# A change to a kernel

A Trainium2 kernel in raw Bass. Each change is traced through the code before it is run; then its result is given, and at the end why.

## The inputs

From the reference program:

~~~python
kernel_name = 'mk_seq_postln_d1_jaxref_r8_7ab0b0'
_drawn_inputs = setup_inputs
def setup_inputs(seed: int=0):
    np.random.seed(seed)
    _w = jnp.asarray
    def _L0_attn_setup():
        import jax, jax.numpy as jnp
        import numpy as np
        import math
        HIDDEN = 128
        HEADS = 16
        HEAD = HIDDEN // HEADS
        B, N = (2, 256)
        NEG_INF = -10000.0
        key = jax.random.key(seed)
        k1, k2, k3, k4, k5 = jax.random.split(key, 5)
        s = 1.0 / math.sqrt(HIDDEN)
        return {'encodings': jax.random.normal(k1, (B, N, HIDDEN), dtype=jnp.float32), 'attn_w': jax.random.uniform(k2, (3 * HIDDEN, HIDDEN), minval=-s, maxval=s, dtype=jnp.float32), 'attn_b': jax.random.uniform(k3, (3 * HIDDEN,), minval=-s, maxval=s, dtype=jnp.float32), 'out_w': jax.random.uniform(k4, (HIDDEN, HIDDEN), minval=-s, maxval=s, dtype=jnp.float32), 'out_b': jax.random.uniform(k5, (HIDDEN,), minval=-s, maxval=s, dtype=jnp.float32)}
    _L0_attn_in = _L0_attn_setup()
    def _L0_ffn_setup():
        import jax, jax.numpy as jnp
        import numpy as np
        INT8_MAX = 127.0
        def _absmax_scale(x, axes):
            amax = jnp.max(jnp.abs(x), axis=axes, keepdims=True)
            return jnp.maximum(amax, 1e-12) / INT8_MAX
        key = jax.random.key(seed)
        k1, k2 = jax.random.split(key)
        lhs = jax.random.normal(k1, (4, 1024, 128), dtype=jnp.float32)
        rhs = jax.random.normal(k2, (128, 128), dtype=jnp.float32)
        return {'lhs': lhs, 'rhs': rhs}
    _L0_ffn_in = _L0_ffn_setup()
    _d = {'L0_attn_encodings': _L0_attn_in['encodings'], 'L0_attn_attn_w': _L0_attn_in['attn_w'], 'L0_attn_attn_b': _L0_attn_in['attn_b'], 'L0_attn_out_w': _L0_attn_in['out_w'], 'L0_attn_out_b': _L0_attn_in['out_b'], 'L0_ffn_rhs': _L0_ffn_in['rhs']}
    _x0 = _d['L0_attn_encodings']
    _d['L0_attn_encodings'] = jax.random.normal(jax.random.fold_in(jax.random.key(seed), 1), (16, 256, 128), dtype=_x0.dtype)
    del _x0
    return _d
def setup_inputs(seed=0):
    import zlib
    import numpy as np
    out = dict(_drawn_inputs(seed))
    spreads = {}
    factors = {}
    for name, (base, spread) in spreads.items():
        noise = np.random.default_rng([zlib.crc32(name.encode()), seed]).standard_normal(out[name].shape)
        drawn = base * np.exp(spread * noise) if base else spread * noise
        out[name] = jnp.asarray(drawn.astype(out[name].dtype))
    for name, factor in factors.items():
        out[name] = (out[name] * factor).astype(out[name].dtype)
    return out
~~~

## The kernel

This version passes the check below. Parts that the changes do not touch are left out, as marked.

~~~python
import concourse.bass as bass
from concourse import mybir
from contextlib import ExitStack
F32 = mybir.dt.float32
BF16 = mybir.dt.bfloat16
ACT = mybir.ActivationFunctionType
ALU = mybir.AluOpType
AX = mybir.AxisListType
NBATCH, TOK, DIM = 16, 256, 128
HEADS, HD = 16, 8
PAIRS = HEADS // 2
TILES = TOK // 128
KB = 64
PARTS = 3
Q_PART = (1, 0, 0, 2, 1, 0)
K_PART = (0, 0, 1, 0, 1, 2)
PART_SLOTS = (2, 1, 0, 0, 0, 0, 1, 2)
RUNS = ((1, 0), (4, 5))
assert all(PART_SLOTS[RUNS[w][r // 3] + r % 3] == part[r] for w, part in enumerate((Q_PART, K_PART)) for r in range(6))
NPROD = len(Q_PART)
ROWS = HD * NPROD
SHIFT_ROW = 124
DEPTH = SHIFT_ROW + 4
WARM = 10
QK_RING, XT_RING, RING = 4, 4, 3
SCALE = float(HD) ** -0.5
MASKED = -1e30
MAGIC = 12582912.0
INT8_MAX = 127.0
EPS = 1e-5
UNITS = [(b * KB, 4 * g + o, n) for g in range(2)
         for b, n in ((0, 2), (1, 2), (2, 4), (3, 4)) for o in range(0, 4, n)]
NU = len(UNITS)
HALF = NU // 2
PV_GROUPS = [(0, 1), (2, 3), (4,), (5,), (6, 7), (8, 9), (10,), (11,)]
NPV = len(PV_GROUPS)
PV_OF_UNIT = {u: n for n, us in enumerate(PV_GROUPS) for u in us}
MAX_BANKS, EXP_BANKS = 2, 3
def real(b):
    return 0 <= b < NBATCH
def phases(phase, before={}):
    for b in range(-3, NBATCH + 3):
        if b in before:
            before[b]()
        phase(b)
def max_unit(b, u):
    return (b + 1, u + HALF) if u < HALF else (b + 2, u - HALF)
def build_program(nc, x, xt, wqkv_t, bqkv, wo_t, bo, rhs_t, out):
    ctx = ExitStack()
    with ctx:
        def sb(name, shape, dt=F32):
            return ctx.enter_context(nc.sbuf_tensor(name, shape, dt))
        def ps(name, shape, dt=F32):
            return ctx.enter_context(nc.psum_tensor(name, shape, dt))
        def sem(name):
            return ctx.enter_context(nc.semaphore(name))
# ... lines 57 to 73 left out
        minus_half = sb("minus_half", [128, TILES])
        warm = sb("warm", [128, 512], BF16)
        table_taken = sb("table_taken", [128, 1])
        ones_b = sb("ones_b", [2, TOK], BF16)
        x_in = [sb(f"x_in{i}", [128, TILES, DIM]) for i in range(RING)]
        xt_in = [sb(f"xt_in{i}", [128, TOK]) for i in range(XT_RING)]
        qk_f = sb("qk_f", [128, 2, TOK])
        qk_rest = sb("qk_rest", [128, 2, TOK])
        qk_parts = sb("qk_parts", [128, len(PART_SLOTS), TOK], BF16)
        part = [qk_parts[:, 2 - n:6 + n:3 + 2 * n, :] for n in range(PARTS)]
        first_again = qk_parts[:, 3:5, :]
        q_move = [sb(f"q_move{i}", [128, PAIRS, TOK], BF16) for i in range(QK_RING)]
        k_stat = [sb(f"k_stat{i}", [128, PAIRS, 2, TOK], BF16) for i in range(QK_RING)]
        v_stat = [sb(f"v_stat{i}", [128, 4, PAIRS, 32]) for i in range(RING)]
# ... lines 88 to 107 left out
        image = [[nc.dram_tensor(f"image{w}{i}", (128, NPROD, TOK), BF16, kind="Internal").ap()
# ... lines 109 to 118 left out
        pool_setup = sem("pool_setup")
        dve_setup = sem("dve_setup")
        pe_setup = sem("pe_setup")
        rows_set = sem("rows_set")
        warm_zeroed = sem("warm_zeroed")
        warmed = sem("warmed")
        ones_loaded = sem("ones_loaded")
        x_loaded = [sem(f"x_loaded{i}") for i in range(RING)]
        xt_loaded = [sem(f"xt_loaded{i}") for i in range(XT_RING)]
        image_written = [sem(f"image_written{i}") for i in range(QK_RING)]
# ... lines 129 to 143 left out
        shift_made = signal("shift_made", 3)
        qk_proj = signal("qk_proj")
        qk_out = signal("qk_out", 4)
        qk_split = signal("qk_split", 4)
# ... lines 148 to 151 left out
        normed = signal("normed", 2)
# ... lines 153 to 156 left out
        y_made = signal("y_made", 5)
        rstd_made = signal("rstd_made", 4)
# ... lines 159 to 169 left out
        def wait(eng, sig, b, n=None):
            if real(b):
                eng.wait_ge(sig[1], per[sig[0]] * b + (per[sig[0]] if n is None else n))
        def wait_ring(eng, sems, b, each, n=1):
            if real(b):
                eng.wait_ge(sems[b % len(sems)], 16 * (each * (b // len(sems)) + n))
        def tiles_of(bank, u):
            key, _, n = UNITS[u]
            e = TOK - key
            return bank[:, 0:n * e].rearrange("k (p q) -> k p q", q=e)
        POOL_FIRST = 8 + 2 + (QK_RING - 1) + (QK_RING - 2)
        POOL_SETUP = POOL_FIRST + 3 * RING
        DVE_SETUP = 10
        block = ctx.enter_context(nc.Block())
        @block.sync
        def _(sp):
            sp.dma_start(xt_in[0][:, :], xt[0]).then_inc(xt_loaded[0], 16)
            sp.dma_start(wqkv[:, :, :], wqkv_t).then_inc(w_in, 16)
            sp.dma_start(bias[:, :], bqkv).then_inc(bias_in, 16)
            sp.dma_start(wo[:, :], wo_t).then_inc(wo_in, 16)
            sp.dma_start(bo_all[:, :], bo.rearrange("(a n) -> a n", a=1).to_broadcast([128, DIM])).then_inc(wo_in, 16)
            sp.dma_start(rhst[:, :], rhs_t).then_inc(rhs_in, 16)
            sp.dma_start(xt_in[1][:, :], xt[1]).then_inc(xt_loaded[1], 16)
            def load_xt(b):
                if not real(b) or b < 2:
                    return
                wait(sp, v_proj, b - XT_RING)
                sp.dma_start(xt_in[b % XT_RING][:, :], xt[b]).then_inc(xt_loaded[b % XT_RING], 16)
            def load_x(b):
                if not real(b):
                    return
                wait(sp, xb_made, b - RING)
                sp.dma_start(x_in[b % RING][:, :, :],
                             x[b].rearrange("(t p) d -> p t d", p=128)).then_inc(x_loaded[b % RING], 16)
            def write_image(b, half):
                if not real(b):
                    return
                wait(sp, qk_split, b, 3 + half)
                if half == 0:
                    wait_ring(sp, qk_loaded, b - QK_RING, 4, 4)
                for w in range(2):
                    at = RUNS[w][half]
                    sp.dma_start(image[w][b % QK_RING][:, 3 * half:3 * half + 3, :],
                                 qk_parts[:, at:at + 3, :]).then_inc(image_written[b % QK_RING], 16)
            def read_image(b):
                if not real(b):
                    return
                wait_ring(sp, image_written, b, 4, 4)
                wait(sp, exp_scores, b - QK_RING)
                slot = b % QK_RING
                for s in range(2):
                    rows = slice(s * ROWS, (s + 1) * ROWS)
                    q = image[0][slot].rearrange("(p s i) r q -> s (i r) p q", s=2, i=HD)
                    k = image[1][slot].rearrange("(p s i) r q -> s (i r) p q", s=2, i=HD)
                    sp.dma_start(q_move[slot][rows, :, :], q[s]).then_inc(qk_loaded[slot], 16)
                    sp.dma_start(k_stat[slot][rows, :, s, :], k[s]).then_inc(qk_loaded[slot], 16)
            def load_shift(b):
                if not real(b):
                    return
                wait(sp, shift_made, b)
                wait(sp, exp_scores, b - QK_RING)
                for part in range(2):
                    row = SHIFT_ROW + 2 * part
                    sp.dma_start(q_move[b % QK_RING][row:row + 2, :, :].rearrange("s p (c q) -> s (p c) q", q=32),
                                 shift[:, part, :]).then_inc(shift_loaded, 16)
            def store(b):
                if not real(b):
                    return
                wait(sp, o_made, b)
                sp.dma_start(out[b].rearrange("(t p) d -> p t d", p=128), o[:, :, :]).then_inc(stored, 16)
            def rows_stand():
                sp.wait_ge(rows_set, 3)
                load_ones((0, 1))
                sp.wait_ge(pool_setup, 1)
            def last_rows_stand():
                sp.wait_ge(pool_setup, POOL_FIRST)
                load_ones(range(2, QK_RING))
            def load_ones(slots):
                for i in slots:
                    for s in range(2):
                        for row in (SHIFT_ROW + s, SHIFT_ROW + 2 + s):
                            sp.dma_start(k_stat[i][row:row + 1, :, s, :],
                                         ones_b[0:1, :].unsqueeze(1).to_broadcast([1, PAIRS, TOK])).then_inc(ones_loaded, 16)
            def phase(b):
                load_xt(b + 4)
                load_x(b)
                write_image(b + 3, 0)
                store(b - 3)
                write_image(b + 3, 1)
                load_shift(b + 1)
                read_image(b + 3)
            phases(phase, {-3: rows_stand, -2: last_rows_stand})
            sp.wait_ge(stored, 16 * NBATCH)
        @block.gpsimd
        def _(pool):
            done = [0]
            def step(ins):
                done[0] += 1
                ins.then_inc(pool_setup, 1)
                pool.wait_ge(pool_setup, done[0])
            step(pool.memset(q_move[0][:, :, :].bitcast(F32), 0.0))
            step(pool.memset(ident[:, :], 0.0))
# ... lines 272 to 279 left out
                m = causal[64 * half:64 * half + 64, :]
                step(pool.affine_select(out=m, in_=m, compare_op=ALU.is_gt, fill=0.0,
                                        base=0, pattern=[[-1, KB]], channel_multiplier=1))
            for i in range(1, QK_RING):
                step(pool.memset(q_move[i][:, :, :].bitcast(F32), 0.0))
            for i in range(2, QK_RING):
                step(pool.memset(k_stat[i][:, :, :, :].bitcast(F32), 0.0))
            assert done[0] == POOL_FIRST, done[0]
            def rest_of_setup():
                for i in range(RING):
                    step(pool.memset(v_stat[i][:, :, :, :], 0.0))
                for i in range(RING):
                    step(pool.memset(v_stat[i][0:64, :, :, HD:HD + 1], 1.0))
                    step(pool.memset(v_stat[i][64:128, :, :, 16 + HD:16 + HD + 1], 1.0))
                assert done[0] == POOL_SETUP, done[0]
            def split(b, last):
                if not real(b) or b == 0:
                    return
                if not last:
                    wait(pool, qk_out, b)
                    pool.tensor_tensor(qk_rest[:, :, :], qk_f[:, :, :], part[0],
                                       ALU.subtract).then_inc(qk_split[1], 1)
                else:
                    wait(pool, qk_split, b, 3)
                    pool.tensor_tensor(part[2], qk_rest[:, :, :], part[1],
                                       ALU.subtract).then_inc(qk_split[1], 1)
            def add_bias(b):
                if not real(b):
                    return
                wait_ring(pool, x_loaded, b, 1)
                wait(pool, y_made, b - 1, 1)
                pool.tensor_tensor(xb[:, :, :], x_in[b % RING][:, :, :],
                                   bo_sum[:, :].unsqueeze(1).to_broadcast([128, TILES, DIM]),
                                   ALU.add).then_inc(xb_made[1], 1)
            def norm_factors(b, n, have, made):
                if not real(b):
                    return
                t, m = rstd[n], moments[n]
                wait(pool, have, b)
                pool.tensor_scalar(t[:, 0, :], m[:, :, 1], EPS, 1.0, ALU.add, ALU.mult).then_inc(made[1], 1)
                wait(pool, made, b, 1)
                pool.tensor_tensor(t[:, 0, :], t[:, 0, :], minus_half[:, :], ALU.pow).then_inc(made[1], 1)
                wait(pool, made, b, 2)
                pool.tensor_tensor(t[:, 1, :], m[:, :, 0], t[:, 0, :], ALU.mult).then_inc(made[1], 1)
                wait(pool, made, b, 3)
                pool.tensor_scalar(t[:, 1, :], t[:, 1, :], -1.0, 0.0, ALU.mult, ALU.add).then_inc(made[1], 1)
            def add_residual(b):
                if not real(b):
                    return
                wait(pool, ffn_scaled, b)
                wait(pool, o_made, b - 1)
                pool.tensor_tensor(r[:, :, :], ffn[:, :, :], z[b % RING][:, :, :], ALU.add).then_inc(r_made[1], 1)
            def sum_stands():
                pool.wait_ge(dve_setup, DVE_SETUP)
            def phase(b):
                add_residual(b - 3)
                split(b + 3, False)
                norm_factors(b - 3, 1, r_stats, rstd2_made)
                split(b + 3, True)
                add_bias(b - 1)
                norm_factors(b - 1, 0, y_made, rstd_made)
            phases(phase, {-2: rest_of_setup, 1: sum_stands})
        @block.scalar
        def _(act):
            def exponentials(b, u):
                if not real(b):
                    return
                key, p0, n = UNITS[u]
                cols = n * (TOK - key)
                wait(act, pv_done, b - 1, PV_OF_UNIT[u] + 1)
                wait(act, exp_scores, b, u + 1)
                act.activation(probs[u][:, 0:cols], exp_bank[u % EXP_BANKS][:, 0:cols], ACT.Exp,
                               scale=SCALE).then_inc(exp_done[1], 1)
            def qk_from_psum(b, w):
                if not real(b):
                    return
                if w == 0:
                    wait(act, qk_proj, b)
                    wait(act, qk_split, b - 1)
                    wait_ring(act, image_written, b - 1, 4, 4)
                src = bank_b[:, w * TOK:(w + 1) * TOK]
                for dst in (part[0][:, w, :], qk_f[:, w, :]):
                    if w == 1:
                        src = bank_b[:, TOK:2 * TOK].rearrange("c (b k) -> c b k", b=4)
                        dst = dst.rearrange("c (k b) -> c b k", b=4)
                    act.activation(dst, src, ACT.Identity, bias=bias[:, w:w + 1]).then_inc(qk_out[1], 1)
            def v_from_psum(b):
                if not real(b):
                    return
                wait(act, v_proj, b)
                wait(act, pv_done, b - RING)
                for s in range(2):
                    half = slice(64 * s, 64 * s + 64)
                    src = bank_a[half, 0:TOK].rearrange("k (b p i) -> k b p i", b=4, i=HD)
                    act.activation(v_stat[b % RING][half, :, :, 16 * s:16 * s + HD], src, ACT.Copy).then_inc(v_out[1], 1)
            def pv_from_psum(b):
                if not real(b):
                    return
                wait(act, pv_done, b)
                wait(act, pv_turned, b - 1)
                act.activation(heads_t[:, :, :], pv_bank[:, :, :], ACT.Copy).then_inc(pv_out[1], 1)
# ... lines 381 to 386 left out
            def norm1(b):
                if not real(b):
                    return
                wait(act, rstd_made, b)
                for t in range(TILES):
                    act.activation(z[b % RING][:, t, :], y[:, t, :], ACT.Identity, bias=rstd[0][:, 1, t:t + 1],
                                   scale=rstd[0][:, 0, t:t + 1]).then_inc(z_made[1], 1)
            def round_z(b):
                if not real(b):
                    return
                wait(act, zscale_made, b)
                wait(act, zq_turned, b - 1)
                for t in range(TILES):
                    act.activation(zq[:, t, :], z[b % RING][:, t, :], ACT.Copy, bias=MAGIC,
                                   scale=zscale[:, 2, t:t + 1]).then_inc(zq_made[1], 1)
            def zq_from_psum(b):
                if not real(b):
                    return
                wait(act, zq_turned, b)
                wait(act, ffn_done, b - 1)
                act.activation(zq_t[:, :], bank_a[:, 0:TOK], ACT.Copy, bias=-MAGIC).then_inc(zq_out[1], 1)
            def norm2(b):
                if not real(b):
                    return
                wait(act, rstd2_made, b)
                if real(b - 1):
                    act.wait_ge(stored, 16 * b)
                for t in range(TILES):
                    act.activation(o[:, t, :], r[:, t, :], ACT.Identity, bias=rstd[1][:, 1, t:t + 1],
                                   scale=rstd[1][:, 0, t:t + 1]).then_inc(o_made[1], 1)
            act.wait_ge(warm_zeroed, 1)
            act.activation(table_taken[:, :], warm[:, 0:1], ACT.Exp).then_inc(warmed, 1)
            act.wait_ge(bias_in, 16)
            def v_columns_stand():
                act.wait_ge(pool_setup, POOL_SETUP)
            def phase(b):
                for u in range(NU):
                    exponentials(b, u)
                    if u == 1:
                        qk_from_psum(b + 3, 0)
                    if u == 2:
                        qk_from_psum(b + 3, 1)
                    if u == 3:
                        pv_from_psum(b - 1)
                    if u == 4:
                        norm1(b - 2)
                    if u == 5:
                        v_from_psum(b + 1)
                    if u == 6:
                        norm2(b - 3)
                    if u == 7:
                        heads_from_psum(b - 1)
                    if u == 9:
                        round_z(b - 2)
                    if u == 11:
                        zq_from_psum(b - 2)
            phases(phase, {-1: v_columns_stand})
        @block.vector
        def _(dve):
            def step(ins, n):
                ins.then_inc(dve_setup, 1)
                dve.wait_ge(dve_setup, n)
            dve.memset(warm[:, :].bitcast(F32), 0.0).then_inc(warm_zeroed, 1)
            dve.memset(ones_b[:, :], 1.0).then_inc(rows_set, 1)
            for i in range(2):
                dve.memset(k_stat[i][:, :, :, :].bitcast(F32), 0.0).then_inc(rows_set, 1)
            dve.memset(part_max[:, :, :], MASKED).then_inc(rows_set, 1)
            dve.wait_ge(rows_set, 4)
            def rhs_scales():
                dve.wait_ge(pool_setup, 10)
                dve.wait_ge(bias_in, 16)
                step(dve.tensor_scalar(bv_all[:, :], ones[:, :], bias[:, 2:3], None, ALU.mult), 1)
                dve.wait_ge(rhs_in, 16)
                step(dve.tensor_reduce(rcol[:, 0:1], rhst[:, :], op=ALU.max, axis=AX.X, apply_absolute_value=True), 2)
                step(dve.tensor_scalar(rcol[:, 1:2], rcol[:, 0:1], 1e-12, 1.0 / INT8_MAX, ALU.max, ALU.mult), 3)
                step(dve.reciprocal(rcol[:, 2:3], rcol[:, 1:2]), 4)
# ... lines 463 to 473 left out
            def maxima(b, u):
                if not real(b):
                    return
                key, p0, n = UNITS[u]
                blk = key // KB
                o32 = part_max[:, blk, :].rearrange("k (p c) -> k p c", c=8)[:, p0:p0 + n, 2 * blk:8]
                wait(dve, max_scores, b, u + 1)
                if u == 0:
                    wait(dve, max_joined, b - 1)
                dve.tensor_reduce(o32, max_bank[u % MAX_BANKS][:, 0:n * (TOK - key)].rearrange("k (c q) -> k c q", q=32),
                                  op=ALU.max, axis=AX.X, apply_transpose=True).then_inc(max_read[1], 1)
            def join_maxima(b):
                if not real(b):
# ... lines 487 to 490 left out
                                  op=ALU.max, axis=AX.X).then_inc(max_joined[1], 1)
            def second_part(b):
                if real(b):
                    wait(dve, qk_split, b, 1)
                    dve.tensor_copy(part[1], qk_rest[:, :, :]).then_inc(qk_split[1], 1)
                    dve.tensor_copy(first_again, part[0]).then_inc(qk_split[1], 1)
            def make_shift(b, step):
                if not real(b):
                    return
                if step == 0:
                    wait(dve, max_turned, b)
                    dve.tensor_reduce(bank_b[:, 64:96], bank_b[:, 0:64].rearrange("c (w q) -> c q w", w=2),
                                      op=ALU.max, axis=AX.X, negate=True).then_inc(shift_made[1], 1)
                elif step == 1:
                    wait(dve, shift_made, b, 1)
                    if b > 0:
                        dve.wait_ge(shift_loaded, 32 * b)
                    dve.tensor_copy(shift[:, 0, :], bank_b[:, 64:96]).then_inc(shift_made[1], 1)
                else:
                    wait(dve, shift_made, b, 2)
                    dve.tensor_tensor(shift[:, 1, :], bank_b[:, 64:96], shift[:, 0, :],
                                      ALU.subtract).then_inc(shift_made[1], 1)
            def normalise(b, step):
                if not real(b):
                    return
                cols = bank_b[:, :].rearrange("q (h c) -> q h c", c=16)
                if step == 0:
                    wait(dve, pv_turned, b)
                    dve.reciprocal(rden[:, :], cols[:, :, HD]).then_inc(normed[1], 1)
                else:
                    wait(dve, normed, b, 1)
                    wait(dve, heads_turned, b - 1)
                    dve.tensor_tensor(heads[:, :, :].rearrange("q t (h i) -> q (t h) i", i=HD), cols[:, :, 0:HD],
                                      rden[:, :].unsqueeze(2).to_broadcast([128, 32, HD]),
                                      ALU.mult).then_inc(normed[1], 1)
# ... lines 526 to 543 left out
            def scales(b, step):
                if not real(b):
                    return
                if step == 0:
                    wait(dve, z_made, b)
                    wait(dve, zq_made, b - 1)
                    wait(dve, ffn_scaled, b - 1)
                    dve.tensor_reduce(zscale[:, 0, :], z[b % RING][:, :, :], op=ALU.max, axis=AX.X,
                                      apply_absolute_value=True).then_inc(zscale_made[1], 1)
                elif step == 1:
                    wait(dve, zscale_made, b, 1)
                    dve.tensor_scalar(zscale[:, 1, :], zscale[:, 0, :], 1e-12, 1.0 / INT8_MAX, ALU.max,
                                      ALU.mult).then_inc(zscale_made[1], 1)
                else:
                    wait(dve, zscale_made, b, 2)
                    dve.reciprocal(zscale[:, 2, :], zscale[:, 1, :]).then_inc(zscale_made[1], 1)
# ... lines 560 to 568 left out
            def second_stats(b, step):
                if not real(b):
                    return
                if step == 0:
                    wait(dve, r_made, b)
                    for t in range(TILES):
                        dve.bn_stats(stats[1][:, t, :], r[:, t, :]).then_inc(r_stats[1], 1)
                else:
                    wait(dve, r_stats, b, 2)
                    wait(dve, rstd2_made, b - 1)
                    for t in range(TILES):
                        dve.bn_aggr(moments[1][:, t, :], stats[1][:, t, :]).then_inc(r_stats[1], 1)
            def phase(b):
                for u in range(NU):
                    if u == HALF:
                        join_maxima(b + 1)
                    maxima(*max_unit(b, u))
                    if u == 0 and b == -2:
                        second_part(b + 3)
                    if u == 1:
                        scale_ffn(b - 3)
                    if u == 3:
                        second_stats(b - 3, 0)
                    if u == 4:
                        second_stats(b - 3, 1)
                    if u == 5:
                        normalise(b - 1, 0)
                        scales(b - 2, 0)
                        normalise(b - 1, 1)
                    if u == 6:
                        scales(b - 2, 1)
                        if b >= -1:
                            second_part(b + 3)
                    if u == 7:
                        make_shift(b + 1, 0)
                        scales(b - 2, 2)
                        make_shift(b + 1, 1)
                    if u == 8:
                        make_shift(b + 1, 2)
                    if u == 9:
                        first_sum(b - 1, 0)
                    if u == 10:
                        first_sum(b - 1, 1)
                    if u == 11:
                        first_sum(b - 1, 2)
            first = 0
            rhs_scales()
            wait(dve, qk_out, first)
            dve.tensor_tensor(qk_rest[:, :, :], qk_f[:, :, :], part[0],
                              ALU.subtract).then_inc(qk_split[1], 1)
            second_part(first)
            wait(dve, qk_split, first, 3)
            dve.tensor_tensor(part[2], qk_rest[:, :, :], part[1],
                              ALU.subtract).then_inc(qk_split[1], 1)
            set_up()
            phases(phase)
        @block.tensor
        def _(pe):
# ... lines 627 to 636 left out
            def scores_for_max(b, u):
# ... lines 638 to 643 left out
                before = u - MAX_BANKS
                wait(pe, max_read, b if before >= 0 else b - 1, before % NU + 1)
                scores(b, u, bank, SHIFT_ROW).then_inc(max_scores[1], 1)
            def scores_for_exp(b, u):
                if not real(b):
                    return
                if u == 0:
                    if b == 0:
                        pe.wait_ge(ones_loaded, 16 * 4 * QK_RING)
                    pe.wait_ge(shift_loaded, 32 * (b + 1))
                before = u - EXP_BANKS
                wait(pe, exp_done, b if before >= 0 else b - 1, before % NU + 1)
                scores(b, u, exp_bank[u % EXP_BANKS], DEPTH).then_inc(exp_scores[1], 1)
            def pv(b, n):
                if not real(b):
# ... lines 659 to 673 left out
            def turn_maxima(b):
                if not real(b):
                    return
                wait(pe, max_joined, b)
                if real(b - 2):
                    wait(pe, normed, b - 2)
                else:
                    wait(pe, qk_out, b + 2)
                for s in range(2):
                    last = pe.matmul(bank_b[64 * s:64 * s + 64, 0:64], key_max[:, :], ident[:, 64 * s:64 * s + 64],
                                     start=True, stop=True)
                last.then_inc(max_turned[1], 1)
            def project_qk(b):
                if not real(b):
                    return
                wait_ring(pe, xt_loaded, b, 1)
                if real(b - 3):
                    wait(pe, shift_made, b - 3)
                else:
                    wait(pe, qk_out, b - 1)
                for w in range(2):
                    last = pe.matmul(bank_b[:, w * TOK:(w + 1) * TOK], wqkv[:, w, :], xt_in[b % XT_RING][:, :],
                                     start=(w == 0), stop=True, skip_group_check=True)
                last.then_inc(qk_proj[1], 1)
            def project_v(b):
# ... lines 699 to 703 left out
                elif real(b - 3):
                    wait(pe, y_made, b - 3, 1)
                else:
                    wait(pe, v_out, b - 1)
# ... lines 708 to 714 left out
            def turn_pv(b):
                if not real(b):
                    return
                wait(pe, pv_out, b)
                if real(b + 4):
                    wait(pe, qk_out, b + 4)
                elif real(b + 1):
                    wait(pe, shift_made, b + 1)
                else:
                    wait(pe, normed, b - 1)
                for t in range(TILES):
                    for g in range(2):
# ... lines 727 to 729 left out
            def turn_heads(b):
                if not real(b):
                    return
                wait(pe, normed, b)
                if real(b + 2):
                    wait(pe, v_out, b + 2)
# ... lines 736 to 759 left out
            def feed_forward(b):
                if not real(b):
                    return
                wait(pe, zq_out, b)
                for t in range(TILES):
                    last = pe.matmul(bank_a[:, t * DIM:(t + 1) * DIM], zq_t[:, t * 128:(t + 1) * 128], rhs_q[:, :],
                                     start=(t == 0), stop=True, skip_group_check=True)
                last.then_inc(ffn_done[1], 1)
            def setup():
                pe.wait_ge(wo_in, 32)
                pe.wait_ge(dve_setup, 7)
                pe.matmul(bank_a[:, 0:DIM], bv_all[:, :], wo[:, :], start=True, stop=True).then_inc(pe_setup, 1)
                pe.matmul(max_bank[0][:, 0:DIM], ones[:, :], rhs_diag[:, :], start=True, stop=True).then_inc(pe_setup, 1)
                pe.wait_ge(dve_setup, 9)
                pe.transpose(bank_a[:, 256:320].bitcast(BF16), rhs_tq[:, :], identb[:, :]).then_inc(pe_setup, 1)
                pe.wait_ge(dve_setup, 10)
            def warm_up(n):
                pe.wait_ge(warm_zeroed, 1)
                for _ in range(n):
                    last = pe.matmul(exp_bank[0][:, :], warm[:, 0:128], warm[:, :], start=True, stop=True)
                last.then_inc(warmed, 1)
            def phase(b):
                for u in range(NU):
                    if b == -2 and u == HALF:
                        setup()
                        warm_up(WARM)
                    scores_for_max(*max_unit(b, u))
                    scores_for_exp(b, u)
                    if b == -1 or (b == -2 and u >= HALF):
                        warm_up(1)
                    if u == 0:
                        pv(b - 1, 5)
                        feed_forward(b - 3)
                        project_qk(b + 3)
                    if u == 1:
                        pv(b - 1, 6)
                    if u == 2:
                        pv(b - 1, 7)
                    if u == 3:
                        project_v(b + 1)
                    if u == 4:
                        turn_pv(b - 1)
                    if u == 5:
                        pv(b, 0)
                    if u == 6:
                        pv(b, 1)
                        turn_heads(b - 1)
                    if u == 7:
                        turn_maxima(b + 1)
                        pv(b, 2)
                    if u == 8:
                        project_out(b - 1)
                    if u == 9:
                        pv(b, 3)
                    if u == 10:
                        pv(b, 4)
                    if u == 11:
                        turn_zq(b - 2)
            pe.wait_ge(w_in, 16)
            phases(phase)
def kernel(L0_attn_encodings, L0_attn_attn_w, L0_attn_attn_b, L0_attn_out_w, L0_attn_out_b, L0_ffn_rhs):
    import numpy as np
    import concourse.bacc as bacc
# ... lines 823 to 836 left out
    args = [nc.dram_tensor(n, a.shape, mybir.dt.from_np(a.dtype), kind="ExternalInput").ap() for n, a in arrays.items()]
    out = nc.dram_tensor("out_dram", (NBATCH, TOK, DIM), F32, kind="ExternalOutput").ap()
# ... lines 839 to 842 left out
~~~

## The check

Each version is built for the chip and then run in the instruction-level simulator with its race detector on. The run must end, and the outputs must be finite and agree with the reference within bounds. A version can fail by a data race, a semaphore race, a deadlock, NaN or inf, wrong values, a read of memory that it has not written, or a refusal by the build. The simulator fills memory that was never written with NaN and refuses most reads of bytes that still belong to an earlier tile.

## Change 1, to the kernel above

~~~diff
--- before.py
+++ after.py
@@ -31,7 +31,7 @@
 UNITS = [(b * KB, 4 * g + o, n) for g in range(2)
          for b, n in ((0, 2), (1, 2), (2, 4), (3, 4)) for o in range(0, 4, n)]
 NU = len(UNITS)
-HALF = NU // 2
+LEAD = 10
 PV_GROUPS = [(0, 1), (2, 3), (4,), (5,), (6, 7), (8, 9), (10,), (11,)]
 NPV = len(PV_GROUPS)
 PV_OF_UNIT = {u: n for n, us in enumerate(PV_GROUPS) for u in us}
@@ -39,12 +39,13 @@
 def real(b):
     return 0 <= b < NBATCH
 def phases(phase, before={}):
-    for b in range(-3, NBATCH + 3):
+    for b in range(-4, NBATCH + 3):
         if b in before:
             before[b]()
         phase(b)
 def max_unit(b, u):
-    return (b + 1, u + HALF) if u < HALF else (b + 2, u - HALF)
+    ahead, unit = divmod(u + LEAD, NU)
+    return b + 1 + ahead, unit
 def build_program(nc, x, xt, wqkv_t, bqkv, wo_t, bo, rhs_t, out):
     ctx = ExitStack()
     with ctx:
@@ -74,14 +75,14 @@
         minus_half = sb("minus_half", [128, TILES])
         warm = sb("warm", [128, 512], BF16)
         table_taken = sb("table_taken", [128, 1])
-        ones_b = sb("ones_b", [2, TOK], BF16)
+        shift_on = sb("shift_on", [128, 2, TOK], BF16)
         x_in = [sb(f"x_in{i}", [128, TILES, DIM]) for i in range(RING)]
         xt_in = [sb(f"xt_in{i}", [128, TOK]) for i in range(XT_RING)]
         qk_f = sb("qk_f", [128, 2, TOK])
         qk_rest = sb("qk_rest", [128, 2, TOK])
-        qk_parts = sb("qk_parts", [128, len(PART_SLOTS), TOK], BF16)
-        part = [qk_parts[:, 2 - n:6 + n:3 + 2 * n, :] for n in range(PARTS)]
-        first_again = qk_parts[:, 3:5, :]
+        qk_parts = [sb(f"qk_parts{i}", [128, len(PART_SLOTS), TOK], BF16) for i in range(2)]
+        part = [[qk_parts[i][:, 2 - n:6 + n:3 + 2 * n, :] for n in range(PARTS)] for i in range(2)]
+        first_again = [qk_parts[i][:, 3:5, :] for i in range(2)]
         q_move = [sb(f"q_move{i}", [128, PAIRS, TOK], BF16) for i in range(QK_RING)]
         k_stat = [sb(f"k_stat{i}", [128, PAIRS, 2, TOK], BF16) for i in range(QK_RING)]
         v_stat = [sb(f"v_stat{i}", [128, 4, PAIRS, 32]) for i in range(RING)]
@@ -177,8 +178,9 @@
             key, _, n = UNITS[u]
             e = TOK - key
             return bank[:, 0:n * e].rearrange("k (p q) -> k p q", q=e)
-        POOL_FIRST = 8 + 2 + (QK_RING - 1) + (QK_RING - 2)
-        POOL_SETUP = POOL_FIRST + 3 * RING
+        POOL_FIRST = 14
+        POOL_ROWS = POOL_FIRST + 2 * (QK_RING - 2)
+        POOL_SETUP = POOL_ROWS + 3 * RING
         DVE_SETUP = 10
         block = ctx.enter_context(nc.Block())
         @block.sync
@@ -210,7 +212,7 @@
                 for w in range(2):
                     at = RUNS[w][half]
                     sp.dma_start(image[w][b % QK_RING][:, 3 * half:3 * half + 3, :],
-                                 qk_parts[:, at:at + 3, :]).then_inc(image_written[b % QK_RING], 16)
+                                 qk_parts[b % 2][:, at:at + 3, :]).then_inc(image_written[b % QK_RING], 16)
             def read_image(b):
                 if not real(b):
                     return
@@ -237,28 +239,26 @@
                     return
                 wait(sp, o_made, b)
                 sp.dma_start(out[b].rearrange("(t p) d -> p t d", p=128), o[:, :, :]).then_inc(stored, 16)
+            def set_shift_rows(slots):
+                for i in slots:
+                    sp.dma_start(k_stat[i][SHIFT_ROW:DEPTH, :, :, :],
+                                 shift_on[SHIFT_ROW:DEPTH, :, :].unsqueeze(1).to_broadcast([4, PAIRS, 2, TOK])).then_inc(ones_loaded, 16)
             def rows_stand():
-                sp.wait_ge(rows_set, 3)
-                load_ones((0, 1))
-                sp.wait_ge(pool_setup, 1)
+                sp.wait_ge(rows_set, 2)
+                sp.wait_ge(pool_setup, POOL_FIRST)
+                set_shift_rows((0, 1))
             def last_rows_stand():
-                sp.wait_ge(pool_setup, POOL_FIRST)
-                load_ones(range(2, QK_RING))
-            def load_ones(slots):
-                for i in slots:
-                    for s in range(2):
-                        for row in (SHIFT_ROW + s, SHIFT_ROW + 2 + s):
-                            sp.dma_start(k_stat[i][row:row + 1, :, s, :],
-                                         ones_b[0:1, :].unsqueeze(1).to_broadcast([1, PAIRS, TOK])).then_inc(ones_loaded, 16)
+                sp.wait_ge(pool_setup, POOL_ROWS)
+                set_shift_rows(range(2, QK_RING))
             def phase(b):
-                load_xt(b + 4)
                 load_x(b)
                 write_image(b + 3, 0)
-                store(b - 3)
                 write_image(b + 3, 1)
                 load_shift(b + 1)
+                load_xt(b + 5)
                 read_image(b + 3)
-            phases(phase, {-3: rows_stand, -2: last_rows_stand})
+                store(b - 3)
+            phases(phase, {-3: rows_stand, -1: last_rows_stand})
             sp.wait_ge(stored, 16 * NBATCH)
         @block.gpsimd
         def _(pool):
@@ -280,11 +280,17 @@
                 m = causal[64 * half:64 * half + 64, :]
                 step(pool.affine_select(out=m, in_=m, compare_op=ALU.is_gt, fill=0.0,
                                         base=0, pattern=[[-1, KB]], channel_multiplier=1))
-            for i in range(1, QK_RING):
-                step(pool.memset(q_move[i][:, :, :].bitcast(F32), 0.0))
-            for i in range(2, QK_RING):
-                step(pool.memset(k_stat[i][:, :, :, :].bitcast(F32), 0.0))
+            step(pool.memset(shift_on[:, :, :], 0.0))
+            for row in (SHIFT_ROW, SHIFT_ROW + 2):
+                step(pool.affine_select(out=shift_on[:, :, :], in_=shift_on[:, :, :], compare_op=ALU.not_equal, fill=1.0,
+                                        base=-row, pattern=[[-1, 2], [0, TOK]], channel_multiplier=1))
+            step(pool.memset(q_move[1][:, :, :].bitcast(F32), 0.0))
             assert done[0] == POOL_FIRST, done[0]
+            def last_rows():
+                for i in range(2, QK_RING):
+                    step(pool.memset(q_move[i][:, :, :].bitcast(F32), 0.0))
+                    step(pool.memset(k_stat[i][:, :, :, :].bitcast(F32), 0.0))
+                assert done[0] == POOL_ROWS, done[0]
             def rest_of_setup():
                 for i in range(RING):
                     step(pool.memset(v_stat[i][:, :, :, :], 0.0))
@@ -295,13 +301,15 @@
             def split(b, last):
                 if not real(b) or b == 0:
                     return
+                first, second, third = part[b % 2]
                 if not last:
                     wait(pool, qk_out, b)
-                    pool.tensor_tensor(qk_rest[:, :, :], qk_f[:, :, :], part[0],
+                    pool.tensor_tensor(qk_rest[:, :, :], qk_f[:, :, :], first,
                                        ALU.subtract).then_inc(qk_split[1], 1)
+                    pool.tensor_copy(first_again[b % 2], first).then_inc(qk_split[1], 1)
                 else:
                     wait(pool, qk_split, b, 3)
-                    pool.tensor_tensor(part[2], qk_rest[:, :, :], part[1],
+                    pool.tensor_tensor(third, qk_rest[:, :, :], second,
                                        ALU.subtract).then_inc(qk_split[1], 1)
             def add_bias(b):
                 if not real(b):
@@ -332,13 +340,13 @@
             def sum_stands():
                 pool.wait_ge(dve_setup, DVE_SETUP)
             def phase(b):
+                norm_factors(b - 2, 0, y_made, rstd_made)
+                split(b + 3, True)
                 add_residual(b - 3)
-                split(b + 3, False)
+                add_bias(b - 1)
                 norm_factors(b - 3, 1, r_stats, rstd2_made)
-                split(b + 3, True)
-                add_bias(b - 1)
-                norm_factors(b - 1, 0, y_made, rstd_made)
-            phases(phase, {-2: rest_of_setup, 1: sum_stands})
+                split(b + 4, False)
+            phases(phase, {-3: last_rows, -1: rest_of_setup, 1: sum_stands})
         @block.scalar
         def _(act):
             def exponentials(b, u):
@@ -355,10 +363,10 @@
                     return
                 if w == 0:
                     wait(act, qk_proj, b)
-                    wait(act, qk_split, b - 1)
-                    wait_ring(act, image_written, b - 1, 4, 4)
+                    wait(act, qk_split, b - 1, 1)
+                    wait_ring(act, image_written, b - 2, 4, 4)
                 src = bank_b[:, w * TOK:(w + 1) * TOK]
-                for dst in (part[0][:, w, :], qk_f[:, w, :]):
+                for dst in (part[b % 2][0][:, w, :], qk_f[:, w, :]):
                     if w == 1:
                         src = bank_b[:, TOK:2 * TOK].rearrange("c (b k) -> c b k", b=4)
                         dst = dst.rearrange("c (k b) -> c b k", b=4)
@@ -366,6 +374,8 @@
             def v_from_psum(b):
                 if not real(b):
                     return
+                if b == 0:
+                    act.wait_ge(pool_setup, POOL_SETUP)
                 wait(act, v_proj, b)
                 wait(act, pv_done, b - RING)
                 for s in range(2):
@@ -417,41 +427,38 @@
             act.wait_ge(warm_zeroed, 1)
             act.activation(table_taken[:, :], warm[:, 0:1], ACT.Exp).then_inc(warmed, 1)
             act.wait_ge(bias_in, 16)
-            def v_columns_stand():
-                act.wait_ge(pool_setup, POOL_SETUP)
             def phase(b):
                 for u in range(NU):
                     exponentials(b, u)
-                    if u == 1:
-                        qk_from_psum(b + 3, 0)
+                    if u == 0:
+                        zq_from_psum(b - 3)
                     if u == 2:
-                        qk_from_psum(b + 3, 1)
+                        norm1(b - 2)
                     if u == 3:
                         pv_from_psum(b - 1)
                     if u == 4:
-                        norm1(b - 2)
-                    if u == 5:
                         v_from_psum(b + 1)
-                    if u == 6:
-                        norm2(b - 3)
                     if u == 7:
+                        round_z(b - 2)
+                    if u == 8:
                         heads_from_psum(b - 1)
                     if u == 9:
-                        round_z(b - 2)
+                        norm2(b - 3)
+                    if u == 10:
+                        qk_from_psum(b + 4, 0)
                     if u == 11:
-                        zq_from_psum(b - 2)
-            phases(phase, {-1: v_columns_stand})
+                        qk_from_psum(b + 4, 1)
+            phases(phase)
         @block.vector
         def _(dve):
             def step(ins, n):
                 ins.then_inc(dve_setup, 1)
                 dve.wait_ge(dve_setup, n)
             dve.memset(warm[:, :].bitcast(F32), 0.0).then_inc(warm_zeroed, 1)
-            dve.memset(ones_b[:, :], 1.0).then_inc(rows_set, 1)
             for i in range(2):
                 dve.memset(k_stat[i][:, :, :, :].bitcast(F32), 0.0).then_inc(rows_set, 1)
             dve.memset(part_max[:, :, :], MASKED).then_inc(rows_set, 1)
-            dve.wait_ge(rows_set, 4)
+            dve.wait_ge(rows_set, 3)
             def rhs_scales():
                 dve.wait_ge(pool_setup, 10)
                 dve.wait_ge(bias_in, 16)
@@ -491,9 +498,8 @@
                                   op=ALU.max, axis=AX.X).then_inc(max_joined[1], 1)
             def second_part(b):
                 if real(b):
-                    wait(dve, qk_split, b, 1)
-                    dve.tensor_copy(part[1], qk_rest[:, :, :]).then_inc(qk_split[1], 1)
-                    dve.tensor_copy(first_again, part[0]).then_inc(qk_split[1], 1)
+                    wait(dve, qk_split, b, 2)
+                    dve.tensor_copy(part[b % 2][1], qk_rest[:, :, :]).then_inc(qk_split[1], 1)
             def make_shift(b, step):
                 if not real(b):
                     return
@@ -580,45 +586,41 @@
                         dve.bn_aggr(moments[1][:, t, :], stats[1][:, t, :]).then_inc(r_stats[1], 1)
             def phase(b):
                 for u in range(NU):
-                    if u == HALF:
+                    maxima(*max_unit(b, u))
+                    if u == 0:
+                        first_sum(b - 2, 2)
+                        if b > -3:
+                            second_part(b + 3)
+                    if u == 1:
                         join_maxima(b + 1)
-                    maxima(*max_unit(b, u))
-                    if u == 0 and b == -2:
-                        second_part(b + 3)
-                    if u == 1:
+                    if u == 2:
                         scale_ffn(b - 3)
                     if u == 3:
+                        make_shift(b + 1, 0)
+                        make_shift(b + 1, 1)
+                    if u == 4:
+                        make_shift(b + 1, 2)
+                        scales(b - 2, 0)
+                    if u == 5:
                         second_stats(b - 3, 0)
-                    if u == 4:
+                        scales(b - 2, 1)
+                    if u == 6:
+                        normalise(b - 1, 0)
                         second_stats(b - 3, 1)
-                    if u == 5:
-                        normalise(b - 1, 0)
-                        scales(b - 2, 0)
+                        scales(b - 2, 2)
                         normalise(b - 1, 1)
-                    if u == 6:
-                        scales(b - 2, 1)
-                        if b >= -1:
-                            second_part(b + 3)
-                    if u == 7:
-                        make_shift(b + 1, 0)
-                        scales(b - 2, 2)
-                        make_shift(b + 1, 1)
-                    if u == 8:
-                        make_shift(b + 1, 2)
-                    if u == 9:
+                    if u == 10:
                         first_sum(b - 1, 0)
-                    if u == 10:
+                    if u == 11:
                         first_sum(b - 1, 1)
-                    if u == 11:
-                        first_sum(b - 1, 2)
-            first = 0
             rhs_scales()
-            wait(dve, qk_out, first)
-            dve.tensor_tensor(qk_rest[:, :, :], qk_f[:, :, :], part[0],
+            wait(dve, qk_out, 0)
+            dve.tensor_tensor(qk_rest[:, :, :], qk_f[:, :, :], part[0][0],
                               ALU.subtract).then_inc(qk_split[1], 1)
-            second_part(first)
-            wait(dve, qk_split, first, 3)
-            dve.tensor_tensor(part[2], qk_rest[:, :, :], part[1],
+            dve.tensor_copy(first_again[0], part[0][0]).then_inc(qk_split[1], 1)
+            second_part(0)
+            wait(dve, qk_split, 0, 3)
+            dve.tensor_tensor(part[0][2], qk_rest[:, :, :], part[0][1],
                               ALU.subtract).then_inc(qk_split[1], 1)
             set_up()
             phases(phase)
@@ -649,7 +651,7 @@
                     return
                 if u == 0:
                     if b == 0:
-                        pe.wait_ge(ones_loaded, 16 * 4 * QK_RING)
+                        pe.wait_ge(ones_loaded, 16 * QK_RING)
                     pe.wait_ge(shift_loaded, 32 * (b + 1))
                 before = u - EXP_BANKS
                 wait(pe, exp_done, b if before >= 0 else b - 1, before % NU + 1)
@@ -675,10 +677,10 @@
                 if not real(b):
                     return
                 wait(pe, max_joined, b)
-                if real(b - 2):
-                    wait(pe, normed, b - 2)
-                else:
+                if real(b + 2):
                     wait(pe, qk_out, b + 2)
+                else:
+                    wait(pe, normed, b - 3)
                 for s in range(2):
                     last = pe.matmul(bank_b[64 * s:64 * s + 64, 0:64], key_max[:, :], ident[:, 64 * s:64 * s + 64],
                                      start=True, stop=True)
@@ -687,7 +689,9 @@
                 if not real(b):
                     return
                 wait_ring(pe, xt_loaded, b, 1)
-                if real(b - 3):
+                if real(b - 5):
+                    wait(pe, normed, b - 5)
+                elif real(b - 3):
                     wait(pe, shift_made, b - 3)
                 else:
                     wait(pe, qk_out, b - 1)
@@ -716,10 +720,8 @@
                 if not real(b):
                     return
                 wait(pe, pv_out, b)
-                if real(b + 4):
-                    wait(pe, qk_out, b + 4)
-                elif real(b + 1):
-                    wait(pe, shift_made, b + 1)
+                if real(b + 2):
+                    wait(pe, shift_made, b + 2)
                 else:
                     wait(pe, normed, b - 1)
                 for t in range(TILES):
@@ -780,43 +782,41 @@
                 last.then_inc(warmed, 1)
             def phase(b):
                 for u in range(NU):
-                    if b == -2 and u == HALF:
-                        setup()
-                        warm_up(WARM)
                     scores_for_max(*max_unit(b, u))
                     scores_for_exp(b, u)
-                    if b == -1 or (b == -2 and u >= HALF):
+                    if b == -1 or (b == -2 and u >= NU - LEAD):
                         warm_up(1)
                     if u == 0:
                         pv(b - 1, 5)
-                        feed_forward(b - 3)
-                        project_qk(b + 3)
                     if u == 1:
                         pv(b - 1, 6)
+                        feed_forward(b - 3)
                     if u == 2:
+                        turn_maxima(b + 1)
                         pv(b - 1, 7)
                     if u == 3:
                         project_v(b + 1)
-                    if u == 4:
+                    if u == 5:
                         turn_pv(b - 1)
-                    if u == 5:
                         pv(b, 0)
                     if u == 6:
                         pv(b, 1)
+                    if u == 7:
                         turn_heads(b - 1)
-                    if u == 7:
-                        turn_maxima(b + 1)
                         pv(b, 2)
-                    if u == 8:
+                    if u == 9:
                         project_out(b - 1)
-                    if u == 9:
+                        project_qk(b + 4)
                         pv(b, 3)
                     if u == 10:
                         pv(b, 4)
                     if u == 11:
                         turn_zq(b - 2)
+            def setup_and_warm_up():
+                setup()
+                warm_up(WARM)
             pe.wait_ge(w_in, 16)
-            phases(phase)
+            phases(phase, {-2: setup_and_warm_up})
 def kernel(L0_attn_encodings, L0_attn_attn_w, L0_attn_attn_b, L0_attn_out_w, L0_attn_out_b, L0_ffn_rhs):
     import numpy as np
     import concourse.bacc as bacc
~~~

### Trace

1. The diff, hunk by hunk.
- `HALF` becomes `LEAD = 10`. `phases` starts at -4. `max_unit` uses `divmod(u + 10, 12)`.
- `ones_b` becomes `shift_on` [128,2,256] bf16.
- `qk_parts`, `part` and `first_again` get two copies, chosen by `b % 2`. `qk_f` and `qk_rest` stay single.
- `POOL_FIRST` is 14. `POOL_ROWS` is new.
- SP: `write_image` takes its source by parity. `set_shift_rows` replaces `load_ones`. `load_xt` runs one batch further ahead and `store` moves to the end of the phase.
- Pool: `shift_on` is built and `last_rows` is added. `split` gains the `first_again` copy and its first half moves to `b + 4`. The phase is reordered.
- ACT: `qk_from_psum` waits `qk_split` of b-1 at 1 and `image_written` of b-2. The setup wait moves into `v_from_psum`. The phase is reordered.
- DVE: `rows_set` ends at 3. `second_part` waits for 2 and does one copy. The phase and the code for batch 0 change.
- PE: the `ones_loaded` target is new, as are the guards on `bank_b` in `turn_maxima`, `project_qk` and `turn_pv`. The phase and the place of setup change.

2. Setup counts. The old `POOL_FIRST` was 8+2+3+2 = 15, of which 5 were the `q_move` and `k_stat` memsets after the affine selects. That leaves 10. The new steps are one memset, two selects and one memset, so 14. `last_rows` adds 2 × 2 = 4, giving `POOL_ROWS` = 18. `POOL_SETUP` is then 27. The asserts hold.

3. Is `shift_on` right and written before it is read? The expression is `p - row - s`, with rows 124 and 126. Fill 1.0 lands at (124, s=0), (125, s=1), (126, 0) and (127, 1), the rows that `load_ones` set with `SHIFT_ROW + s` and `SHIFT_ROW + 2 + s`. Each select goes through `step`, which waits. SP waits `pool_setup` at 14, and `rows_set` at 2 covers both `k_stat` memsets by DVE. Four DMAs of 16 give 64 = `16 * QK_RING`. This part closes.

4. Image slots. `part[i]` covers slots (2,5), (1,6) and (0,7); `first_again` covers 3 and 4. Half 0 writes slots 1..3 and 4..6, so it needs the first part, its copy and the second part: three increments of `qk_split`. Half 1 needs the fourth. For b ≥ 1 Pool makes increments 1 and 2, DVE 3 and Pool 4. For b = 0 DVE makes all four. The totals agree with `signal("qk_split", 4)`.

5. Parity reuse. ACT writes `part[b % 2][0]` after `wait_ring(act, image_written, b - 2, 4, 4)`, which covers all four DMA reads of that copy. Those DMAs in turn waited for every splitting step of b-2. The double buffer closes.

6. `qk_f` reuse. ACT overwrites it for b after `wait(act, qk_split, b - 1, 1)`, the completed subtraction of b-1, its only reader. This closes too.

7. `qk_rest` is still one buffer. What orders the write for b after the reads for b-1? The old chain was ACT waiting for all four `qk_split` increments of b-1 before it raised `qk_out` of b. ACT now waits for one only. For b ≥ 2, Pool's `split(b-1, True)` precedes `split(b, False)` in its program: it waits `qk_split` of b-1 at 3, so DVE's copy out of `qk_rest` is complete. The cross-engine pair closes for these trips.

8. Trip b = 1. Pool in phase -3 runs `last_rows`, then `split(0, True)`, which leaves at `if not real(b) or b == 0`, so it waits for nothing. Then `split(1, False)` does `wait(pool, qk_out, 1)` and writes `qk_rest`. DVE meanwhile handles batch 0: its subtraction writes `qk_rest`, `second_part(0)` reads it at `dve.tensor_copy(part[b % 2][1], qk_rest[:, :, :])`, and the last subtraction reads it again.

9. Does `qk_out` of 1 carry those DVE reads? ACT raises it in phase -3, u = 10 and 11. Its waits are `qk_proj` of 1, `qk_split` ≥ 1, and `image_written` of -1, which is not real and emits nothing. The value 1 is DVE's first subtraction, before both reads. PE's `project_qk(1)` in phase -3 waits `xt_loaded[1]`, loaded at the start by SP without a wait, and `qk_out` of 0, since 1-3 and 1-5 are not real. PE's `setup_and_warm_up` comes only before phase -2. `max_unit(-3, u)` gives batches -2 and -1, neither real.

10. Does Pool have another wait on DVE by then? `norm_factors`, `add_residual` and `add_bias` are all for batches that are not real. `sum_stands`, which waits `dve_setup`, comes before phase 1. The remaining waits are on Pool's own `pool_setup`. `signal` and `set_up` are left out, but `set_up` follows the DVE code for batch 0 and cannot order Pool ahead of it. Hence nothing orders Pool's write of `qk_rest` for batch 1 after DVE's two reads for batch 0. The Trainium skill's overview says that engines run in parallel and synchronize only through semaphores. Pool's 18 setup steps may make it late in time, but a delay is no edge.

11. The same gap reaches `qk_split`. Pool's two increments for batch 1 can raise the count while `wait(dve, qk_split, 0, 3)` or SP's `wait(sp, qk_split, b, 3 + half)` for batch 0 still needs DVE's. Different increments can meet one wait. The conflicting write belongs to the same Pool instruction that makes the first such increment, and that increment fires on completion.

12. `bank_b`, briefly. `turn_maxima(b+1)` waits `qk_out` of b+3, raised in ACT's phase b-1. `turn_pv(b-1)` waits `shift_made` of b+1, raised by DVE at u = 4 before PE's u = 5. `project_qk(b+4)` waits `normed` of b-1, raised at u = 6. Each comes earlier than its waiter, so no cycle appears. In the tail, `turn_maxima` falls back on `normed`, which follows the last `turn_pv`.

13. `load_xt(5)` in SP's phase 0 waits `v_proj` of 1, from PE's phase 0, u = 3. The images PE needs up to there were read in earlier SP phases, so no hang shows. The left-out lines of `project_v` and `scores` are not judged.

14. Weighing. In the steady state the cross-engine pair closes, and so does the two-copy `qk_parts`. The start does not: batch 0 is split on DVE, batch 1 on Pool, and the weakened ACT wait removed the only edge between them on `qk_rest`. That lack of order holds on every schedule. The semaphore ambiguity is its companion, second because the data access precedes its increment. The forecast is a data race on `qk_rest` at Pool's first subtraction.

Verdict before the run: it fails with a data race (chance of passing: 10 in 100).

### Result

The version failed with a data race.

~~~text
RaceCondition: Single-core race (core 0)
WRITE(qk_rest) without proper synchronization with prior op READ(qk_rest) which is DVE instruction #12, but this WRITE is only synchronized with DVE instructions through #9.
Prior Instruction I-1983 : DVE TensorTensor wait:S[qk_split]>=3 out=[dt.bfloat16@qk_parts0_set:[[2048, 128], [1792, 2], [1, 256]]] in=[dt.float32@qk_rest_set:[[512, 128], [1, 512]], dt.bfloat16@qk_parts0_set+256:[[2048, 128], [1280, 2], [1, 256]]] op=AluOpType.subtract  update:S[qk_split]++1
Current Instruction I-461 :  PL TensorTensor wait:S[qk_out]>=8 out=[dt.float32@qk_rest_set:[[512, 128], [1, 512]]] in=[dt.float32@qk_f_set:[[512, 128], [1, 512]], dt.bfloat16@qk_parts1_set+512:[[2048, 128], [768, 2], [1, 256]]] op=AluOpType.subtract  update:S[qk_split]++1
~~~

## Trying a fix

Steps 7 to 10 found this. Pool I-461 is `split(1, False)`, released at `qk_out` 8; DVE #12, I-1983, is batch 0's last subtraction, but that release carries DVE only through #9. The repair must put all four `qk_split` increments of batch 0 before Pool's write, also mending step 11.

~~~diff
--- before.py
+++ after.py
@@ -305,4 +305,5 @@
                 if not last:
                     wait(pool, qk_out, b)
+                    wait(pool, qk_split, b - 1)
                     pool.tensor_tensor(qk_rest[:, :, :], qk_f[:, :, :], first,
                                        ALU.subtract).then_inc(qk_split[1], 1)
~~~

For b = 1 the new wait asks `qk_split` for 4, reached only by DVE's last subtraction, so both reads precede Pool's write and its increments. For later b it asks for 4b, reached by `split(b - 1, True)` earlier in Pool's program. DVE's batch 0 work needs nothing from Pool after setup step 10, so no cycle appears. The remaining risk is another fault hidden behind this one, likely in the reordered phases with left-out waits. Chance of passing: 77 in 100.

The patched version passed the check.

The pass confirms that the added `wait(pool, qk_split, b - 1)` suffices in the simulator; the patched version was not run on a chip. It cures the fault. Pool's first subtraction and `first_again` copy for batch 1 can no longer overlap DVE's batch 0 steps; later trips gain only a wait on Pool's own last step. Restoring ACT's full `qk_split` wait for every b would likely also do.

## Why change 1 failed

By the code and the message, a write must be ordered after every earlier read of the same bytes on another engine, by a wait or a chain of waits. Before the change, ACT's `wait(act, qk_split, b - 1)` and `wait_ring(act, image_written, b - 1, 4, 4)` gave `qk_out` that cover. A chip could be harmed (not run): the Trainium skill's architecture page says that engines run in parallel and synchronize only through semaphores, so DVE could split batch 0 with batch 1's remainder.

The trace in hindsight. Steps 7 to 10 decided it. Step 14 is false in "removed the only edge": the earlier kernel had two, since `wait_ring(act, image_written, b - 1, 4, 4)` also covered the reads. SP's second-half images waited for `qk_split` of batch 0 at 4. The change weakened both. Step 5 is too broad in "waited for every splitting step of b-2": for b = 2 in the failing version, the mixed increments of step 11 could release SP's image DMAs of batch 0 before DVE's last steps.

Step 11's mixed increments are not named by the message. The patched version does not have them, because Pool waits for all four of batch 0 before its own two. Step 13 left the unprinted lines of `project_v` and `scores` unjudged, and the fault did not lie there.

To carry over. When a change double-buffers some operands and relaxes the waits that guarded them, check every neighbouring buffer that stayed single, especially in a first trip that another engine handles.
